# A change to a kernel

A Trainium2 kernel in raw Bass. Each change is traced through the code before it is run; then its result is given, and at the end why.

## The inputs

The reference program's inputs, by name, type and shape:

~~~text
x: float32 [128, 128, 128]
adj: float32 [128, 128, 128]
L0_gnn_epsilon: float32 []
L0_gnn_W1: float32 [128, 512]
L0_gnn_b1: float32 [512]
L0_gnn_rms_weight: float32 [512]
L0_gnn_W2: float32 [512, 128]
L0_gnn_b2: float32 [128]
L0_ffn_gate_w: float32 [128, 16]
L0_ffn_gate_b: float32 [16]
L0_ffn_w1: float32 [16, 128, 256]
L0_ffn_b1: float32 [16, 256]
L0_ffn_w2: float32 [16, 256, 128]
L0_ffn_b2: float32 [16, 128]
L0_ffn_gamma: float32 [128]
L0_ffn_beta: float32 [128]
~~~

## The kernel

This version passes the check below. Parts that the changes do not touch are left out, as marked.

~~~python
import concourse.bass as bass
from concourse import mybir
from contextlib import ExitStack
P = 128
NB = 128
GB = 4
NG = NB // GB
D = 128
H = 512
HC = H // P
E = 16
TOPK = 2
F = 256
FC = F // P
TOK = NB * P
ROW = D + 4
TILE = 256
TH = TILE // P
CAP = TOK + TILE
RING = 3
# ... lines 21 to 27 stand in the diff
SEGS = (2, 4, 6, 9, 12, 15, 18, 21, 25, FULL_AT)
NS = len(SEGS) + 2
LAG = 3
MIX_FROM = max(FIRST + 4 * min(c for c in SEGS if c > g) + E - 1 + LAG - 4 * g for g in range(FULL_AT))
MIXED = (NT - MIX_FROM) // GB
# ... lines 33 to 39 stand in the diff
LN_EPS = 1e-5
RMS_EPS = 1e-6
def gnn_moe(nc, x, adj_t, eps, w1, b1, rms_w, w2, b2, gate_w, gate_b, w_exp, w2_exp, b2_exp, gamma, beta, out):
    fp32, bf16, i32, u32 = mybir.dt.float32, mybir.dt.bfloat16, mybir.dt.int32, mybir.dt.uint32
    ALU, ACT, AX = mybir.AluOpType, mybir.ActivationFunctionType, mybir.AxisListType
    dispatched = nc.dram_tensor("dispatched", [(E + 1) * CAP, ROW], fp32, kind="Internal").ap()
    results = nc.dram_tensor("results", [NT * TILE, D], fp32, kind="Internal").ap()
# ... lines 47 to 49 left out
    with ctx:
        def sb(name, shape, dt=fp32):
            return ctx.enter_context(nc.sbuf_tensor(name, shape, dt))
# ... lines 53 to 60 left out
        before = sb("before", [P, P], bf16)
        iota_e = sb("iota_e", [P, E], i32)
        base_i = sb("base_i", [P, E], i32)
        base_e = sb("base_e", [P, E])
        iota_ti = sb("iota_ti", [P, 2], i32)
        iota_t = sb("iota_t", [P, 2])
        eps_sb = sb("eps_sb", [P, 1])
        w1_sb = sb("w1_sb", [P, H])
        w2_sb = sb("w2_sb", [P, HC, D])
        b1_sb = sb("b1_sb", [P, HC])
# ... lines 71 to 77 stand in the diff
        ln_eps4 = sb("ln_eps4", [P, 1])
        rms_eps = sb("rms_eps", [P, 1])
        gram = sb("gram", [P, D])
# ... lines 81 to 89 left out
        xs = sb("xs", [P, NB, D])
# ... lines 91 to 99 left out
        prod = sb("prod", [P, GB * P])
        rms_r = sb("rms_r", [GB, RING, P])
        rms_b = sb("rms_b", [P, RING, GB * P])
        rows = sb("rows", [P, RING, GB, TOPK, ROW])
# ... lines 104 to 113 left out
        slot_i = sb("slot_i", [P, RING, GB * TOPK], i32)
        slots = sb("slots", [P, NG, GB * TOPK])
        place = sb("place", [P, NG, GB * TOPK], i32)
        above_i = sb("above_i", [P, E], i32)
# ... lines 118 to 121 left out
        tot = sb("tot", [P, E])
        hist = sb("hist", [P, FULL_AT, GB, E], bf16)
        nt_i = sb("nt_i", [P, 2, NS, E], i32)
# ... lines 125 to 140 stand in the diff
        away = sb("away", [P, E])
        need = sb("need", [1, NS - 1], i32)
        need_f = sb("need_f", [1, 1])
        done_w = sb("done_w", [1, LAG])
        run2 = sb("run2", [P, 2, 3 * E])
        pick = sb("pick", [P, 2 * E])
        room = work[:, :, :, :].rearrange("p a b c -> p (a b c)")
# ... lines 148 to 151 left out
        table = sb("table", [1, NT + RING2, 3], i32)
        pad_row = sb("pad_row", [1, E], i32)
        pad = sb("pad", [P, TH, ROW])
        tin = sb("tin", [P, RING2, TH, ROW])
        wts = sb("wts", [P, RING2, WROW])
        w2_all = sb("w2_all", [P, FC, E * D])
        tut = sb("tut", [P, 2, TILE])
        hid = sb("hid", [P, 2, FC, TILE])
# ... lines 160 to 165 stand in the diff
        results_by_part = results.rearrange("(p a) d -> p a d", p=P)
        g3 = xn
        o3 = agg[:].rearrange("p k (j d) -> p k j d", d=D)
        bank = [ctx.enter_context(nc.psum_tensor(f"bank{k}", [P, 512], fp32)) for k in range(8)]
        h_ps, agg_ps, out_ps, q_ps, misc_ps = bank[0:4], bank[4], bank[5], bank[6], bank[7]
        tut_ps, hid_ps, exp_ps = bank[0:2], bank[2:4], bank[4:6]
# ... lines 172 to 233 left out
        b2_cut = sem("b2_cut")
# ... lines 235 to 243 left out
        padded = sem("padded")
        tin_in = ring_of("tin_in", RING2)
        wts_in = ring_of("wts_in", RING2)
# ... lines 247 to 254 left out
        t_out = sem("t_out")
        t_kept = ring_of("t_kept", RING2)
# ... lines 257 to 272 left out
        def count(i, n, per=1, each=RING):
            return per * n if i is None else i * (per * each) + per * n
        def has(i, g, n=NG):
            return i is not None or 0 <= g < n
        def pipeline(eng, step, first, lead, turns, last, each=RING):
            for t in range(first, lead):
                step(None, t)
            with eng.Fori(0, turns) as i:
                for k in range(each):
                    step(i, lead + k)
# ... lines 283 to 296 stand in the diff
                if turn < MIXED:
                    post_step(turn, (quarter,))
# ... lines 299 to 303 left out
        def pad_rows(r):
            return dispatched[bass.ds(r, TILE), :].rearrange("(p a) w -> p a w", a=TH)
        block = ctx.enter_context(nc.Block())
        @block.sync
        def _(sp):
            sp.dma_start(w1_sb[:], w1).then_inc(w1_in, 16)
            sp.dma_start(b1_sb[:], b1).then_inc(w1_in, 16)
            def step(i, t):
                g = t + 7
                if has(i, g):
                    k = g % RING
                    if g >= RING:
                        sp.wait_ge(bn_done[0], count(i, g - RING + 1))
                    b = count(i, g, GB)
                    sp.dma_start(xs[:, bass.ds(b, GB), :], x[:, bass.ds(b, GB), :]).then_inc(x_in[k], 16)
                g = t + 5
                if has(i, g):
                    k = g % RING
                    if g >= RING:
                        sp.wait_ge(agg_done, count(i, g - RING + 1))
                    sp.dma_start(adj_sb[:, k], adj_t[:, bass.ds(count(i, g, GB), GB), :]).then_inc(adj_in[k], 16)
                g = t + 1
                if has(i, g):
                    k = g % RING
                    sp.wait_ge(rb_out, count(i, g + 1))
                    sp.dma_start(r_row[k], rms_r[:, k, :]).then_inc(r_moved[k], 16)
                    sp.wait_ge(r_moved[k], count(i, g // RING + 1, 16, 1))
                    sp.dma_start(rms_b[:, k], r_row[k].rearrange("j n -> (j n)").partition_broadcast(P))\
                        .then_inc(rb_in[k], 16)
                if i is None and t == -5:
                    sp.dma_start(w2_sb[:], w2).then_inc(mid_in, 16)
                if i is None and t == 0:
                    sp.wait_ge(made2, N_MADE2)
                if has(i, t, NT * TILE // P // BLANK):
                    sp.dma_start(results_by_part[:, bass.ds(count(i, t, BLANK), BLANK), :], blank).then_inc(zeroed, 16)
            pipeline(sp, step, *P1)
            sp.wait_ge(b2_cut, 1)
            sp.dma_start(b2_split.rearrange("k (e d) -> e k d", d=D), b2e_part[:]).then_inc(b2_moved, 16)
            sp.wait_ge(b2_moved, 16)
# ... lines 343 to 381 stand in the diff
            for r in starts:
                sp.dma_start(pad_rows(r), pad[:]).then_inc(padded, 16)
            sp.wait_ge(table_done, 1)
            sp.wait_ge(kept_done, 1)
            def all_dispatched():
# ... lines 387 to 400 stand in the diff
                tile_step(None, t)
                turn, quarter = divmod(t - MIX_FROM, GB)
# ... lines 403 to 406 left out
            for k in range(RING):
                sp.wait_ge(stored[k], 16 * len(range(k, NG, RING)))
        @block.gpsimd
        def _(pool):
# ... lines 411 to 420 left out
            nc.gpsimd.memset(rows[:], 0.0).then_inc(ini2, 1)
            nc.gpsimd.memset(pad[:], 0.0).then_inc(ini2, 1)
            nc.gpsimd.memset(carry[:, 0], 0.0).then_inc(made2, 1)
            nc.gpsimd.iota(iota_e[:], pattern=[[1, E]], base=0, channel_multiplier=0).then_inc(made2, 1)
            nc.gpsimd.iota(base_i[:], pattern=[[CAP, E]], base=0, channel_multiplier=0).then_inc(made2, 1)
            nc.gpsimd.iota(above_i[:], pattern=[[CAP, E]], base=CAP, channel_multiplier=0).then_inc(made2, 1)
            nc.gpsimd.memset(tout[:], 0.0).then_inc(made2, 1)
# ... lines 428 to 431 left out
            for values, full, back in ((cap_t[:], CAP_T, (1 - E) * CAP_T), (jump[:, 1], 1, 1 - E)):
                nc.gpsimd.memset(values[:, :, 0:E - 1], float(full)).then_inc(made2, 1)
                nc.gpsimd.memset(values[:, 0:NS - 1, E - 1:E], float(back)).then_inc(made2, 1)
                nc.gpsimd.memset(values[:, NS - 1:NS, E - 1:E], float(full)).then_inc(made2, 1)
            nc.gpsimd.memset(hot[:], 0.0).then_inc(made2, 1)
            pool.wait_ge(made2, N_MADE2)
            def step(i, t):
                g = t - 3
                if has(i, g):
                    k = g % RING
                    pool.wait_ge(slot_done, count(i, g + 1))
                    pool.wait_ge(tanh_done, count(i, g + 1))
                    pool.nop(nofuse=True)
                    for n in range(GB * TOPK):
                        nc.gpsimd.indirect_dma_start(
                            dispatched, bass.IndirectOffsetOnAxis(slot_i[:, k, n:n + 1], 0),
                            rows[:, k, n // TOPK, n % TOPK, :], None).then_inc(scattered[k], 16)
# ... lines 449 to 451 left out
            _, needs = nc.values_load_multi_w_load_instructions(
                need[0:1, :], engines=[mybir.EngineType.Pool], min_val=FIRST, max_val=NT + LAG)
            for g in range(NG):
                if g == 0 or g in SEGS:
                    pool.wait_ge(t_out, needs[len([c for c in SEGS if c <= g])])
# ... lines 457 to 461 left out
                for n in range(GB * TOPK):
                    nc.gpsimd.indirect_dma_start(
                        moe_of(g)[:, n // TOPK, n % TOPK, :], None, results,
                        bass.IndirectOffsetOnAxis(place[:, g, n:n + 1], 0)).then_inc(moe_in[g % RINGM], 16)
        @block.tensor
        def _(pe):
# ... lines 468 to 482 left out
            def step(i, t):
# ... lines 484 to 572 left out
                if has(i, g):
                    pe.wait_ge(prod_done, count(i, g + 1))
                    for j in range(GB):
                        last = nc.tensor.matmul(q_ps[:, j:j + 1], prod[:, j * P:(j + 1) * P], ones_f[:],
                                                start=True, stop=True)
                    last.then_inc(ms_done, 1)
                if i is None and t == EARLY_STEP:
# ... lines 580 to 586 left out
                if has(i, g):
                    if i is None and g == 0:
# ... lines 589 to 594 left out
                if i is None and t == NG - 1:
# ... lines 596 to 600 left out
                    last.then_inc(past_done, 1)
            pipeline(pe, step, *P1[:3], NG)
# ... lines 603 to 609 stand in the diff
                if has(i, n, NT):
                    k = n % RING2
                    pe.wait_ge(tin_in[k], count(i, n // RING2 + 1, 16, 1))
                    if n >= 2:
                        pe.wait_ge(t_ut, count(i, n - 1, 1, RING2))
                    for a in range(TH):
                        last = nc.tensor.transpose(tut_ps[n % 2][:, a * P:(a + 1) * P], tin[:, k, a, 0:D],
                                                   ident[:])
                    last.then_inc(t_tr, 1)
                n = t
                if has(i, n, NT):
                    k = n % RING2
                    pe.wait_ge(wts_in[k], count(i, n // RING2 + 1, 16, 1))
                    pe.wait_ge(t_ut, count(i, n + 1, 1, RING2))
                    if n >= 2:
                        pe.wait_ge(t_relu, count(i, n - 1, 1, RING2))
                    for c in range(FC):
                        last = nc.tensor.matmul(hid_ps[n % 2][:, c * TILE:(c + 1) * TILE],
                                                wts[:, k, c * P:(c + 1) * P], tut[:, n % 2, :],
                                                start=True, stop=True)
                    last.then_inc(t_h, 1)
                n = t - 1
                if has(i, n, NT):
                    k = n % RING2
                    pe.wait_ge(t_relu, count(i, n + 1, 1, RING2))
                    if n >= 2:
                        pe.wait_ge(t_out, count(i, n - 1, 1, RING2))
                    nc.tensor.matmul(exp_ps[n % 2][:, 0:TH * D].rearrange("p (a d) -> p a d", d=D), ones_b[0:3, :],
                                     b2e[0:3, bass.ds(e, D)].unsqueeze(1).broadcast_to([3, TH, D]),
                                     start=True, stop=False)
                    for a in range(TH):
                        for c in range(FC):
                            last = nc.tensor.matmul(exp_ps[n % 2][:, a * D:(a + 1) * D],
                                                    hid[:, n % 2, c, a * P:(a + 1) * P],
                                                    w2_all[:, c, bass.ds(e, D)],
                                                    start=False, stop=(a == TH - 1 and c == FC - 1))
                    last.then_inc(t_o, 1)
            step(None, NG)
# ... lines 648 to 653 left out
            tile_step(None, -1)
            tile_step(None, 0)
            step(None, NG + 1)
            tile_step(None, 1)
            step(None, NG + 2)
            tile_step(None, 2)
            pe.wait_ge(carry_done, NG)
            pe.wait_ge(slote_done, NG)
            pe.wait_ge(ms_out, NG)
            for j in range(GB):
# ... lines 664 to 683 stand in the diff
            act.dma_start(rms_sb[:], rms_w).then_inc(eps_in, 16)
            act.dma_start(gw_sb[:], gate_w).then_inc(mid_in, 16)
            act.dma_start(b2_sb[:], b2.partition_broadcast(P)).then_inc(mid_in, 16)
            act.dma_start(gb_sb[:], gate_b.partition_broadcast(P)).then_inc(mid_in, 16)
            act.dma_start(b2e_sb[:], b2_exp).then_inc(late_in, 16)
            act.dma_start(gamma_sb[:], gamma.partition_broadcast(P)).then_inc(late_in, 16)
# ... lines 690 to 696 stand in the diff
                    nc.scalar.activation(sd[:, 0, g % RING, :], bn[:, 0, g % RING, :, 2], ACT.Sqrt,
                                         bias=ln_eps[:, 0:1], scale=1.0 / D).then_inc(sd_done[0], 1)
# ... lines 699 to 708 left out
                if i is None and 2 <= t < 2 + FC:
# ... lines 710 to 717 left out
                if has(i, g):
                    k = g % RING
                    if i is None and g == 0:
# ... lines 721 to 725 left out
                    for j in range(GB):
                        last = nc.scalar.activation(
                            rows[:, k, j, :, 0:D],
                            xs[:, bass.ds(count(i, g, GB) + j, 1), :].broadcast_to([P, TOPK, D]),
# ... lines 730 to 736 left out
                if has(i, g):
# ... lines 738 to 742 left out
                    for j in range(GB):
                        last = nc.scalar.activation(
                            xn[:, k, j, :],
# ... lines 746 to 751 stand in the diff
                    nc.scalar.activation(ut[:], misc_ps[:, :], ACT.Copy).then_inc(ut_out, 1)
                def half_gap(g):
                    act.wait_ge(gap_done, count(i, g + 1))
                    gap = rows[:, g % RING, :, :, D + 1:D + 2].rearrange("p j c o -> p (j c o)")
# ... lines 756 to 766 left out
            pipeline(act, step, *P1[:3], NG)
            def tile_step(i, t):
                n = t
                if has(i, n, NT):
                    k = n % RING2
                    if n >= 2:
                        act.wait_ge(t_o, count(i, n - 1, 1, RING2))
                    act.wait_ge(t_h, count(i, n + 1, 1, RING2))
                    for c in range(FC):
                        last = nc.scalar.activation(
                            hid[:, n % 2, c, :], hid_ps[n % 2][:, c * TILE:(c + 1) * TILE], ACT.Relu,
# ... lines 778 to 795 stand in the diff
                    if half == 0:
                        if g >= RING:
# ... lines 798 to 824 left out
        def _(dve):
            n = [0]
            def link(ins):
                n[0] += 1
                ins.then_inc(tab, 1)
                dve.wait_ge(tab, n[0])
# ... lines 831 to 849 left out
            def setup_tiles():
# ... lines 851 to 855 left out
                link(nc.vector.tensor_copy(iota_ef[:], iota_e[:]))
                link(nc.vector.tensor_copy(b2e_part[:, 0], b2e_sb[:]))
                link(nc.vector.tensor_tensor(b2e_rest[:, 0], b2e_sb[:], b2e_part[:, 0], ALU.subtract))
                link(nc.vector.tensor_copy(b2e_part[:, 1], b2e_rest[:, 0]))
                link(nc.vector.tensor_tensor(b2e_rest[:, 1], b2e_rest[:, 0], b2e_part[:, 1], ALU.subtract))
                nc.vector.tensor_copy(b2e_part[:, 2], b2e_rest[:, 1]).then_inc(b2_cut, 1)
            def tiles_of(totals, s, n, more):
                link(nc.vector.tensor_scalar(nt_i[:, 0, s:s + n, :], totals, float(more), None, ALU.add))
                link(nc.vector.tensor_single_scalar(nt_i[:, 1, s:s + n, :], nt_i[:, 0, s:s + n, :],
                                                    TILE.bit_length() - 1, op=ALU.arith_shift_right))
            def running_sum(s, n):
                for step in range(4):
                    a, b = run[:, step % 2, s:s + n, :], run[:, (step + 1) % 2, s:s + n, :]
# ... lines 869 to 883 stand in the diff
                    link(nc.vector.tensor_scalar(nt_e[:, 0, 0], early_c[:, 0], float(TILE - 1), None, ALU.add))
                    link(nc.vector.tensor_scalar(nt_e[:, 0, 1], early_c[:, 1], 0.0, None, ALU.add))
                    link(nc.vector.tensor_single_scalar(nt_e[:, 1], nt_e[:, 0], TILE.bit_length() - 1,
                                                        op=ALU.arith_shift_right))
                    link(nc.vector.tensor_copy(nt_ef[:], nt_e[:, 1]))
                if part == 1:
                    link(nc.vector.tensor_tensor(pick[:, 0:E], full, ceil, ALU.min))
                    link(nc.vector.tensor_tensor(pick[:, E:], full, pick[:, 0:E], ALU.subtract))
                    link(nc.vector.tensor_copy(run2[:, 0, E:], pick[:]))
                for step in {1: (0,), 2: (1, 2, 3, 4)}.get(part, ()):
                    a, b = run2[:, step % 2], run2[:, (step + 1) % 2]
                    link(nc.vector.tensor_tensor(b[:, E:], a[:, E:], a[:, E - (1 << step):3 * E - (1 << step)], ALU.add))
                if part == 3:
                    link(nc.vector.scalar_tensor_tensor(out=fill[:], in0=pick[:], scalar=float(FIRST),
                                                        in1=run2[:, 1, E:], op0=ALU.add, op1=ALU.subtract))
                    link(nc.vector.scalar_tensor_tensor(out=fill[:], in0=fill[:], scalar=0.0, in1=pick[:],
                                                        op0=ALU.max, op1=ALU.min))
                    link(nc.vector.tensor_tensor(upto_t[:, 1, :], fill[:, 0:E], fill[:, E:], ALU.add))
                    link(nc.vector.tensor_copy(run[:, 0, NS - 1, E // 2:], upto_t[:, 1, :]))
# ... lines 903 to 916 stand in the diff
            def tiles_by_then():
                dve.wait_ge(past_done, 1)
                past = q_ps[:, 0:FULL_AT * E].rearrange("p (s e) -> p s e", e=E)
                for first, step, n, at in ((0, 2, 3, 0), (6, 3, 5, 3), (21, 4, 2, 8)):
                    link(nc.vector.tensor_scalar(
                        nt_i[:, 0, at:at + n],
                        past[:, first:first + step * n].rearrange("p (b c) e -> p b c e", c=step)[:, :, step - 1],
                        float(TILE - 1), None, ALU.add))
# ... lines 925 to 936 stand in the diff
            def statistics(ln, i, g):
                for q in range(GB // 2):
                    last = pair_statistics(ln, g % RING, q, xs[:, bass.ds(count(i, g, GB) + 2 * q, 2), :])
# ... lines 940 to 950 left out
            def step(i, t):
                if i is None and t == -4:
                    setup_gram()
                if i is None and t == -1:
                    setup_out()
# ... lines 956 to 961 stand in the diff
                    dve.wait_ge(cleared, 3)
                g = t - 3
                if has(i, g):
                    k = g % RING
                    dve.wait_ge(lg_done, count(i, g + 1))
                    nc.vector.tensor_tensor(lgs[:], misc_ps[:, 0:GB * E].rearrange("p (j e) -> p j e", e=E),
                                            gb_sb[:, :].unsqueeze(1).broadcast_to([P, GB, E]), ALU.add)\
# ... lines 969 to 979 left out
                    nc.vector.tensor_tensor(rows[:, k, :, 0, D + 1:D + 2], top_v[:, :, 0:1], top_v[:, :, 1:2],
                                            ALU.subtract)
                    nc.vector.tensor_tensor(rows[:, k, :, 1, D + 1:D + 2], top_v[:, :, 1:2], top_v[:, :, 0:1],
                                            ALU.subtract).then_inc(gap_done, 1)
                    dve.wait_ge(topi_done, count(i, g + 1))
                    nc.vector.tensor_tensor(
                        hot[:], iota_e[:, :].unsqueeze(1).unsqueeze(1).broadcast_to([P, GB, TOPK, E]),
                        top_i[:, :, 0:TOPK].unsqueeze(3).broadcast_to([P, GB, TOPK, E]), ALU.is_equal)\
# ... lines 988 to 1071 left out
                if has(i, g):
                    dve.wait_ge(ms_done, count(i, g + 1))
                    if i is None and t == EARLY_STEP:
# ... lines 1075 to 1079 left out
                if i is None and EARLY_STEP < t < NG:
                    early_tiles(t - EARLY_STEP - 1)
            pipeline(dve, step, *P1[:3], NG)
            over = prod[:].rearrange("p (n e) -> p n e", e=E)
            of_entries = lambda a: a.unsqueeze(1).broadcast_to([P, PG * GB * TOPK, E])
            def places(i, c):
                groups = bass.ds(count(i, c, PG, 1), PG)
                own = slots[:, groups, :].rearrange("p g n -> p (g n)")
                link_p = count(i, 3 * c, 1, 3)
                nc.vector.tensor_tensor(over, own.unsqueeze(2).broadcast_to([P, PG * GB * TOPK, E]), of_entries(above[:]),
# ... lines 1090 to 1097 left out
            def totals():
                dve.wait_ge(tot_done, 1)
                link(nc.vector.tensor_copy(tot[:], misc_ps[:, 0:E]))
# ... lines 1101 to 1117 stand in the diff
                link(nc.vector.tensor_scalar(t_r[:], t_r[:], float(TILE), None, ALU.mult))
                link(nc.vector.tensor_tensor(t_n[:, 0], t_r[:].unsqueeze(2).broadcast_to([P, 2, E]),
                                             above[:].unsqueeze(1).broadcast_to([P, 2, E]), ALU.is_ge))
# ... lines 1121 to 1131 stand in the diff
                nc.vector.tensor_copy(table[:, RING2:, 2], misc_ps[0:1, 0:NT]).then_inc(kept_done, 1)
            def tile_step(i, t):
                n = t + 1
                if has(i, n, NT):
                    dve.wait_ge(t_tr, count(i, n + 1, 1, RING2))
                    if n >= 2:
                        dve.wait_ge(t_h, count(i, n - 1, 1, RING2))
                    nc.vector.tensor_copy(tut[:, n % 2, :], tut_ps[n % 2][:, 0:TILE]).then_inc(t_ut, 1)
                n = t - 1
                if has(i, n, NT):
# ... lines 1142 to 1164 stand in the diff
                    dve.wait_ge(t_kept[(n - LAG) % RING2], 16 * ((n - LAG) // RING2 + 1))
                    nc.vector.memset(done_w[:, n - NT:n - NT + 1], 0.0).then_inc(t_out, 1)
                if i is None and t in PLACES_AT:
# ... lines 1168 to 1188 stand in the diff
                    dve.wait_ge(p_sd, g + 1)
                    nc.vector.reciprocal(rs[:, 0, k], sd[:, 0, k, :]).then_inc(p_rs, 1)
# ... lines 1191 to 1205 left out
            def weigh(g):
                if 0 <= g < NG:
                    k = g % RING
                    dve.wait_ge(p_n, g + 1)
                    nc.vector.tensor_tensor(g3[:, k], n3[:, k],
                                            gamma_sb[:, :].unsqueeze(1).broadcast_to([P, GB, D]), ALU.mult)\
# ... lines 1212 to 1241 left out
def kernel(**inputs):
# ... lines 1243 to 1247 left out
    w_exp = np.concatenate([
# ... lines 1249 to 1269 left out
~~~

## The check

Each version is built for the chip and then run in the instruction-level simulator with its race detector on. The run must end, and the outputs must be finite and agree with the reference within bounds. A version can fail by a data race, a semaphore race, a deadlock, NaN or inf, wrong values, a read of memory that it has not written, or a refusal by the build. The simulator fills memory that was never written with NaN and refuses most reads of bytes that still belong to an earlier tile. The race detector takes semaphore waits and drains, with what follows from them, as order. Queue order serves between TensorE's matmuls and transposes, except in the row-tile case below; on another engine it does not order a compute instruction's write after an earlier compute instruction's read, whatever the distance. It also counts as data races, when nothing orders them, two engines on one PSUM bank and 32-partition quadrant, reads included; two matmuls from different row tiles of one tiling mode into one bank and quadrant; and two Pool instructions in which different Q7 cores both read or both write the same 16 partitions, the cores being counted from each operand's start partition. A wait on an engine's compute instruction covers its earlier compute instructions. Most reads of SBUF or PSUM bytes last written under another tensor's name are refused, padding included.

## Change 1, to the kernel above

~~~diff
--- before.py
+++ after.py
@@ -21,7 +21,8 @@
 RING2 = 6
 NT = TOK * TOPK // TILE + E - 1
 CAP_T = CAP // TILE
-FIRST = 10
+FIRST = 15
+EARLY = 2 * RING2
 EARLY_AT = 22
 EARLY_STEP = EARLY_AT + 3
 FULL_AT = 29
@@ -33,7 +34,7 @@
 RINGM = 9
 BLANK = 11
 PG = 4
-PLACES_AT = (6, 38, 52, 64, 76, 88, 100)
+PLACES_AT = (EARLY, 38, 52, 64, 76, 88, 100)
 ROOM_M = 6
 NQ = NS * E
 WROW = F + FC
@@ -71,7 +72,6 @@
         rms_sb = sb("rms_sb", [P, HC])
         b2_sb = sb("b2_sb", [P, D])
         b2e_sb = sb("b2e_sb", [E, D])
-        b2e_rest = sb("b2e_rest", [E, 2, D])
         b2e_part = sb("b2e_part", [E, 3, D], bf16)
         b2e = sb("b2e", [3, E * D], bf16)
         ln_eps = sb("ln_eps", [P, 1])
@@ -125,16 +125,17 @@
         nt_f = sb("nt_f", [P, NS - 1, E])
         upto_t = sb("upto_t", [P, NS + 1, E])
         run = sb("run", [P, 2, NS, E // 2 + E])
+        b2e_rest = run[0:E].rearrange("p q s e -> p (q s e)")[:, 0:2 * D].rearrange("p (q d) -> p q d", q=2)
         sum_t = sb("sum_t", [P, NS])
         end_t = sb("end_t", [P, NS, E])
         jump = sb("jump", [P, 2, NS, E])
         cap_t = sb("cap_t", [P, NS, E])
         fill = sb("fill", [P, 2 * E])
         iota_ef = sb("iota_ef", [P, E])
-        f_m = sb("f_m", [1, 2, RING2, E])
-        f_s = sb("f_s", [1, 2, RING2])
-        f_r = sb("f_r", [1, RING2])
-        first_table = sb("first_table", [1, RING2, 2], i32)
+        f_m = prod[0:1, 0:2 * EARLY * E].rearrange("p (q t e) -> p q t e", q=2, e=E)
+        f_s = sb("f_s", [1, 2, EARLY])
+        f_r = sb("f_r", [1, EARLY])
+        first_table = sb("first_table", [1, EARLY, 2], i32)
         early_c = sb("early_c", [P, 2, E])
         nt_e = sb("nt_e", [P, 2, 2, E], i32)
         nt_ef = sb("nt_ef", [P, 2, E])
@@ -160,6 +161,7 @@
         w1t_sb = hid[:, 0].rearrange("p c n -> p (c n)").rearrange("p (c d) -> p c d", d=D)
         gate = sb("gate", [P, 2, TH])
         tout = sb("tout", [P, RING2, TH, D])
+        tout_first = room[:, 0:RING2 * TILE].rearrange("p (k a d) -> p k a d", a=TH, d=D)
         more_room = rows[:].rearrange("p k b c w -> p (k b c w)")
         n3 = adj_sb
         blank = tout[:].rearrange("p k a d -> p (k a) d")[:, 0:BLANK]
@@ -283,14 +285,14 @@
             for t in range(lead + turns * each, last):
                 step(None, t)
         P1 = (-7, 7, (NG - 7 - 7) // RING, NG + 3)
-        P2 = (-1, 7, (NB - 2) // RING2, NT + 1)
+        P2 = (EARLY, EARLY + 1, (NT - EARLY) // RING2, NT + 1)
         def moe_of(g):
             k = g % RINGM
             part, k = (room, k) if k < ROOM_M else (more_room, k - ROOM_M)
             n = GB * TOPK * D
             return part[:, k * n:(k + 1) * n].rearrange("p (j c d) -> p j c d", j=GB, c=TOPK)
         def tiles_and_groups(eng, tile_step, post_step, tail_step):
-            pipeline(eng, tile_step, RING2, 2 * RING2 + 1, NG // RING2 - 1, MIX_FROM, RING2)
+            pipeline(eng, tile_step, EARLY, EARLY + 1, (NG - 1) // RING2, MIX_FROM, RING2)
             for t in range(MIX_FROM, NT + 1 + LAG):
                 tile_step(None, t)
                 turn, quarter = divmod(t - MIX_FROM, GB)
@@ -343,39 +345,45 @@
             sp.dma_start(b2e[:], b2_split).then_inc(b2_in, 16)
             sp.wait_ge(made2, N_MADE2)
             sp.dma_start(pad_rows(E * CAP), pad[:]).then_inc(padded, 16)
-            def tile_step(i, t, entries=table, ahead=None):
+            def places_of(entries, at, hi, lo=0):
+                _, got = nc.values_load_multi_w_load_instructions(
+                    entries[0:1, bass.ds(at, 1), lo:hi].rearrange("p t q -> p (t q)"),
+                    engines=[mybir.EngineType.SP], min_val=0, max_val=E * CAP,
+                    skip_runtime_bounds_check_because="the table holds rows of the tile list alone")
+                return got
+            def tile_load(n, row, of_w):
+                k = n % RING2
+                r = nc.s_assert_within(row, 0, E * CAP, skip_runtime_bounds_check_because="clamped in the tile list")
+                w = nc.s_assert_within(of_w, 0, (E - 1) * P,
+                                       skip_runtime_bounds_check_because="clamped in the tile list")
+                sp.dma_start(tin[:, k], dispatched[bass.ds(r, TILE), :].rearrange("(a p) w -> p a w", p=P))\
+                    .then_inc(tin_in[k], 16)
+                sp.dma_start(wts[:, k], w_exp[bass.ds(w, P), :]).then_inc(wts_in[k], 16)
+            def tile_store(n, row, of_tile):
+                d = nc.s_assert_within(row, 0, (NT - 1) * TILE,
+                                       skip_runtime_bounds_check_because="tiles lie densely there")
+                sp.dma_start(results[bass.ds(d, TILE), :].rearrange("(a p) d -> p a d", p=P), of_tile)\
+                    .then_inc(t_kept[n % RING2], 16)
+            def tile_step(i, t, ahead=None):
                 n = t + 4
-                at = count(i, n, 1, RING2)
                 loads, keeps = has(i, n, NT), has(i, n - RING2, NT)
                 if loads or keeps:
-                    k = n % RING2
-                    lo, hi = 0 if loads else 2, 3 if keeps else 2
-                    _, got = nc.values_load_multi_w_load_instructions(
-                        entries[0:1, bass.ds(at, 1), lo:hi].rearrange("p t q -> p (t q)"),
-                        engines=[mybir.EngineType.SP], min_val=0, max_val=E * CAP,
-                        skip_runtime_bounds_check_because="the table holds rows of the tile list alone")
+                    got = places_of(table, count(i, n, 1, RING2), 3 if keeps else 2, 0 if loads else 2)
                     if keeps:
                         sp.wait_ge(t_out, count(i, n - RING2 + 1, 1, RING2))
-                        d = nc.s_assert_within(got[-1], 0, (NT - 1) * TILE,
-                                               skip_runtime_bounds_check_because="tiles lie densely there")
-                        sp.dma_start(results[bass.ds(d, TILE), :].rearrange("(a p) d -> p a d", p=P), tout[:, k])\
-                            .then_inc(t_kept[k], 16)
+                        tile_store(n, got[-1], tout[:, n % RING2])
                     if ahead is not None:
                         ahead()
                     if loads:
-                        r = nc.s_assert_within(got[0], 0, E * CAP,
-                                                skip_runtime_bounds_check_because="clamped in the tile list")
-                        w = nc.s_assert_within(got[1], 0, (E - 1) * P,
-                                                skip_runtime_bounds_check_because="clamped in the tile list")
-                        sp.dma_start(tin[:, k], dispatched[bass.ds(r, TILE), :].rearrange("(a p) w -> p a w", p=P))\
-                            .then_inc(tin_in[k], 16)
-                        sp.dma_start(wts[:, k], w_exp[bass.ds(w, P), :]).then_inc(wts_in[k], 16)
+                        tile_load(n, got[0], got[1])
             sp.wait_ge(zeroed, NT * TILE // P // BLANK * 16)
             sp.wait_ge(first_done, 1)
             for k in range(RING):
                 sp.wait_ge(scattered[k], 16 * GB * TOPK * len(range(k, EARLY_AT, RING)))
-            for n in range(RING2):
-                tile_step(None, n - 4, entries=first_table)
+            for n in range(EARLY):
+                if n >= RING2:
+                    sp.wait_ge(t_out, n - RING2 + 1)
+                tile_load(n, *places_of(first_table, n, 2))
             sp.wait_ge(pad_done, 1)
             _, starts = nc.values_load_multi_w_load_instructions(
                 pad_row[0:1, 0:E // 2], engines=[mybir.EngineType.SP], min_val=0, max_val=E * CAP)
@@ -387,14 +395,17 @@
                 sp.wait_ge(padded, 16 * (E + 1))
                 for k in range(RING):
                     sp.wait_ge(scattered[k], 16 * GB * TOPK * len(range(k, NG, RING)))
-            for n in range(RING2, FIRST):
+            for n in range(EARLY, FIRST):
                 tile_step(None, n - 4)
+            for n in range(RING2):
+                sp.wait_ge(t_out, n + 1)
+                tile_store(n, places_of(table, n + RING2, 3, 2)[0], tout_first[:, n])
             tile_step(None, FIRST - 4, ahead=all_dispatched)
             def store(g):
                 if 0 <= g < NG:
                     sp.wait_ge(p_o, g + 1)
                     sp.dma_start(out[:, g * GB:(g + 1) * GB, :], o3[:, g % RING]).then_inc(stored[g % RING], 16)
-            lead = RING2 + 1
+            lead = EARLY + 1
             turns = (MIX_FROM - lead) // RING2
             pipeline(sp, tile_step, FIRST - 3, lead, turns, MIX_FROM, RING2)
             for t in range(MIX_FROM, NT + RING2 - 4):
@@ -603,7 +614,7 @@
             def tile_step(i, t):
                 n = t - 1
                 if has(i, n, NT):
-                    listed = first_table if i is None and n < RING2 else table
+                    listed = first_table if i is None and n < EARLY else table
                     e = pe.value_load(listed[0:1, bass.ds(count(i, n, 1, RING2), 1), 1], min_val=0,
                                       max_val=(E - 1) * D)
                 n = t + 1
@@ -664,20 +675,22 @@
                 last = nc.tensor.matmul(misc_ps[:, 0:E], ones_b[:], carry[:, NG % RING, j, :],
                                         start=(j == 0), stop=(j == GB - 1))
             last.then_inc(tot_done, 1)
-            tile_step(None, 3)
-            tile_step(None, 4)
+            for t in range(3, 9):
+                tile_step(None, t)
             pe.wait_ge(cols_done, 1)
             for q in range(2):
                 nc.tensor.transpose(q_ps[0:1, q * (P + E):q * (P + E) + P], t_c[:, q, 0:1], ident[:])
                 last = nc.tensor.transpose(q_ps[0:1, q * (P + E) + P:(q + 1) * (P + E)], t_c[0:E, q, 1:2],
                                            ident[0:E, 0:E])
             last.then_inc(rows_done, 1)
+            tile_step(None, 9)
             pe.wait_ge(back_done, 1)
             nc.tensor.transpose(misc_ps[0:1, 0:P], t_c[:, 2, 0:1], ident[:])
             nc.tensor.transpose(misc_ps[0:1, P:P + E], t_c[0:E, 2, 1:2], ident[0:E, 0:E]).then_inc(rows_done, 1)
-            tile_step(None, 5)
+            tile_step(None, 10)
+            tile_step(None, 11)
             pe.wait_ge(table_done, 1)
-            pipeline(pe, tile_step, RING2, P2[1], P2[2], P2[3], RING2)
+            pipeline(pe, tile_step, *P2, RING2)
         @block.scalar
         def _(act):
             act.dma_start(eps_sb[:], eps.partition_broadcast(P)).then_inc(eps_in, 16)
@@ -690,7 +703,7 @@
             act.dma_start(beta_sb[:], beta.partition_broadcast(P)).then_inc(late_in, 16)
             act.wait_ge(made, N_MADE)
             act.wait_ge(eps_in, 32)
-            def step(i, t):
+            def step(i, t, ahead_of_ut=None):
                 g = t + 3
                 if has(i, g):
                     act.wait_ge(bn_done[0], count(i, g + 1))
@@ -746,6 +759,8 @@
                             xs[:, bass.ds(count(i, g, GB) + j, 1), :].rearrange("p o d -> p (o d)"),
                             ACT.Identity, bias=nb[:, 0, k, j:j + 1], scale=rs[:, 0, k, j:j + 1])
                     last.then_inc(xn_done, 1)
+                if ahead_of_ut is not None:
+                    ahead_of_ut()
                 g = t - 2
                 if has(i, g):
                     act.wait_ge(ut_done, count(i, g + 1))
@@ -778,18 +793,19 @@
                             bias=wts[:, k, F + c:F + c + 1], scale=2.0)
                     last.then_inc(t_relu, 1)
             step(None, NG)
-            tile_step(None, 0)
-            step(None, NG + 1)
+            step(None, NG + 1, ahead_of_ut=lambda: tile_step(None, 0))
             tile_step(None, 1)
             step(None, NG + 2)
-            for t in range(2, 5):
+            for t in range(2, 7):
                 tile_step(None, t)
             act.wait_ge(pad_done, 1)
             _, starts = nc.values_load_multi_w_load_instructions(
                 pad_row[0:1, E // 2:E], engines=[mybir.EngineType.Activation], min_val=0, max_val=E * CAP)
-            for r in starts:
-                act.dma_start(pad_rows(r), pad[:]).then_inc(padded, 16)
-            tile_step(None, 5)
+            for t in range(7, 11):
+                for r in starts[2 * (t - 7):2 * (t - 6)]:
+                    act.dma_start(pad_rows(r), pad[:]).then_inc(padded, 16)
+                tile_step(None, t)
+            tile_step(None, 11)
             def normalise(g, half):
                 if 0 <= g < NG:
                     k = g % RING
@@ -869,15 +885,17 @@
                     link(nc.vector.tensor_tensor(b[:, :, E // 2:], a[:, :, E // 2:],
                                                  a[:, :, E // 2 - (1 << step):E // 2 + E - (1 << step)], ALU.add))
             flat = lambda a: a.rearrange("p s e -> p (s e)")
-            def segments(s, n):
-                link(nc.vector.tensor_tensor(run[:, 0, s:s + n, E // 2:], upto_t[:, s + 1:s + 1 + n, :],
-                                             upto_t[:, s:s + n, :], ALU.subtract))
-                running_sum(s, n)
-                link(nc.vector.tensor_tensor(end_t[:, s:s + n, :], run[:, 0, s:s + n, E // 2:],
-                                             sum_t[:, s:s + n].unsqueeze(2).broadcast_to([P, n, E]), ALU.add))
-                link(nc.vector.tensor_tensor(flat(jump[:, 0, s:s + n]), flat(upto_t[:])[:, s * E + 1:(s + n) * E + 1],
-                                             flat(upto_t[:])[:, (s + 1) * E:(s + n + 1) * E], ALU.subtract))
-                link(nc.vector.tensor_tensor(jump[:, 0, s:s + n], jump[:, 0, s:s + n], cap_t[:, s:s + n], ALU.add))
+            def segments(part):
+                if part == 0:
+                    link(nc.vector.tensor_tensor(run[:, 0, :, E // 2:], upto_t[:, 1:NS + 1, :], upto_t[:, 0:NS, :],
+                                                 ALU.subtract))
+                    running_sum(0, NS)
+                if part == 1:
+                    link(nc.vector.tensor_tensor(end_t[:], run[:, 0, :, E // 2:],
+                                                 sum_t[:].unsqueeze(2).broadcast_to([P, NS, E]), ALU.add))
+                    link(nc.vector.tensor_tensor(flat(jump[:, 0]), flat(upto_t[:])[:, 1:NS * E + 1],
+                                                 flat(upto_t[:])[:, E:(NS + 1) * E], ALU.subtract))
+                    link(nc.vector.tensor_tensor(jump[:, 0], jump[:, 0], cap_t[:], ALU.add))
             def early_tiles(part):
                 ceil, full = nt_ef[:, 0], nt_ef[:, 1]
                 if part == 0:
@@ -903,14 +921,14 @@
                 if part == 4:
                     running_sum(NS - 1, 1)
                 if part == 5:
-                    across = lambda a: a.unsqueeze(1).broadcast_to([1, RING2, E])
+                    across = lambda a: a.unsqueeze(1).broadcast_to([1, EARLY, E])
                     link(nc.vector.tensor_scalar(away[:], upto_t[:, 1, :], -1.0, float(CAP_T), ALU.mult, ALU.add))
                     link(nc.vector.tensor_tensor(f_m[:, 0], across(run[0:1, 0, NS - 1, E // 2:]),
-                                                 iota_ef[0:1, 0:RING2].unsqueeze(2).broadcast_to([1, RING2, E]),
+                                                 iota_ef[0:1, 0:EARLY].unsqueeze(2).broadcast_to([1, EARLY, E]),
                                                  ALU.is_le))
                     link(nc.vector.tensor_tensor(f_m[:, 1], f_m[:, 0], across(away[0:1, :]), ALU.mult))
                     link(nc.vector.tensor_reduce(f_s[:], f_m[:], axis=AX.X, op=ALU.add))
-                    link(nc.vector.tensor_tensor(f_r[:], f_s[:, 1, :], iota_ef[0:1, 0:RING2], ALU.add))
+                    link(nc.vector.tensor_tensor(f_r[:], f_s[:, 1, :], iota_ef[0:1, 0:EARLY], ALU.add))
                     link(nc.vector.tensor_scalar(first_table[:, :, 0], f_r[:], float(TILE), None, ALU.mult))
                     nc.vector.tensor_scalar(first_table[:, :, 1], f_s[:, 0, :], float(P), None, ALU.mult)\
                         .then_inc(first_done, 1)
@@ -925,12 +943,11 @@
                 link(nc.vector.tensor_single_scalar(nt_i[:, 1, 0:NS - 2], nt_i[:, 0, 0:NS - 2],
                                                     TILE.bit_length() - 1, op=ALU.arith_shift_right))
                 link(nc.vector.tensor_copy(nt_f[:, 0:NS - 2], nt_i[:, 1, 0:NS - 2, :]))
-            def lists_of_tiles():
+            def ends_of_lists():
                 link(nc.vector.tensor_tensor(upto_t[:, 2:NS, :], nt_f[:, 0:NS - 2, :],
                                              upto_t[:, 1:2, :].broadcast_to([P, NS - 2, E]), ALU.max))
                 link(nc.vector.tensor_reduce(sum_t[:], upto_t[:, 0:NS, :], axis=AX.X, op=ALU.add))
                 nc.vector.tensor_scalar(need[:, 0:NS - 2], sum_t[0:1, 2:NS], float(LAG), None, ALU.add).then_inc(need_done, 1)
-                segments(0, NS - 1)
             def pair_statistics(ln, k, q, rows_of_two):
                 return nc.vector.bn_stats(bn[:, ln, k, 2 * q:2 * q + 2, :].rearrange("p j s -> p (j s)"),
                                           rows_of_two.rearrange("p j d -> p d j"))
@@ -956,6 +973,7 @@
                 if i is None and t == 1:
                     setup_tiles()
                 if i is None and t == 2:
+                    dve.wait_ge(b2_cut, 1)
                     nc.vector.memset(run[:], 0.0).then_inc(cleared, 1)
                     nc.vector.memset(upto_t[:, 0, :], 0.0).then_inc(cleared, 1)
                     nc.vector.memset(run2[:], 0.0).then_inc(cleared, 1)
@@ -1101,17 +1119,19 @@
                 nc.vector.tensor_tensor(pad_row[:], base_e[0:1, :], tot[0:1, :], ALU.add).then_inc(pad_done, 1)
                 tiles_of(tot[:].unsqueeze(1), NS - 1, 1, TILE - 1)
                 link(nc.vector.tensor_copy(upto_t[:, NS, :], nt_i[:, 1, NS - 1, :]))
-                segments(NS - 1, 1)
+            def table_sums():
                 for kind in range(2):
                     for half in range(2):
                         link(nc.vector.scalar_tensor_tensor(out=t_m[:, kind, half], in0=flat(end_t[:]),
                                                             scalar=iota_t[:, half:half + 1], in1=flat(jump[:, kind]),
                                                             op0=ALU.is_le, op1=ALU.mult))
+            def table_columns():
                 link(nc.vector.tensor_reduce(t_s[:], t_m[:], axis=AX.X, op=ALU.add))
                 link(nc.vector.tensor_tensor(t_r[:], t_s[:, 0], iota_t[:], ALU.add))
                 link(nc.vector.tensor_scalar(t_c[:, 0], t_r[:], float(TILE), float(E * CAP), ALU.mult, ALU.min))
                 nc.vector.tensor_scalar(t_c[:, 1], t_s[:, 1], float(E - 1), float(P), ALU.min, ALU.mult)\
                     .then_inc(cols_done, 1)
+            def ways_back():
                 link(nc.vector.tensor_scalar(closer[:], upto_t[:, NS, :], float(-CAP_T), float(TILE), ALU.add, ALU.mult))
                 link(nc.vector.scalar_tensor_tensor(out=closer[:, E - 1:E], in0=upto_t[:, NS, 0:1], scalar=float(-TILE),
                                                     in1=closer[:, E - 1:E], op0=ALU.mult, op1=ALU.add))
@@ -1121,11 +1141,12 @@
                 link(nc.vector.tensor_tensor(t_n[:, 1], t_n[:, 0], closer[:].unsqueeze(1).broadcast_to([P, 2, E]), ALU.mult))
                 link(nc.vector.tensor_reduce(t_c[:, 2], t_n[:, 1], axis=AX.X, op=ALU.add))
                 nc.vector.tensor_tensor(t_c[:, 2], t_c[:, 2], t_r[:], ALU.add).then_inc(back_done, 1)
-            def tables():
+            def table_kept():
                 dve.wait_ge(rows_done, 1)
                 found = q_ps[0:1, 0:2 * (P + E)].rearrange("p (q t) -> p q t", q=2)
                 nc.vector.tensor_copy(table[:, 0:NT, 0:2].rearrange("p t q -> p q t"), found[:, :, 0:NT])\
                     .then_inc(table_done, 1)
+            def ways_back_kept():
                 link(nc.vector.tensor_reduce(need_f[:], upto_t[0:1, NS, :], axis=AX.X, op=ALU.add))
                 nc.vector.tensor_scalar(need[:, NS - 2:], need_f[:], float(LAG), None, ALU.add).then_inc(need_done, 1)
                 dve.wait_ge(rows_done, 2)
@@ -1142,23 +1163,24 @@
                     k = n % RING2
                     nc.vector.tensor_scalar(gate[:, n % 2], tin[:, k, :, D + 1], 0.5, 0.5, ALU.mult, ALU.add)\
                         .then_inc(t_gate, 1)
-                b = t - 7
+                b = t - EARLY - 1
                 if has(i, b, NG):
                     xb = xs[:, bass.ds(count(i, b, GB, RING2), GB), :]
                     nc.vector.tensor_tensor(xb, xb, beta_sb[:, :].unsqueeze(1).broadcast_to([P, GB, D]), ALU.add)\
                         .then_inc(beta_in, 1)
                 if has(i, n, NT):
-                    if i is None and n == RING2:
-                        for k in range(RING2 - LAG):
-                            dve.wait_ge(t_kept[k], 16)
+                    if i is None and n == EARLY:
+                        for k in range(RING2):
+                            dve.wait_ge(t_kept[k], 16 * len(range(k, EARLY - LAG, RING2)))
                         k = n % RING2
-                    if n >= RING2:
+                    if i is not None or n >= EARLY:
                         dve.wait_ge(t_kept[(n - LAG) % RING2], count(i, (n - LAG) // RING2 + 1, 16, 1))
                     dve.wait_ge(t_o, count(i, n + 1, 1, RING2))
                     dve.wait_ge(t_gate, count(i, n + 1, 1, RING2))
+                    into = tout_first if i is None and n < RING2 else tout
                     for a in range(TH):
                         last = nc.vector.scalar_tensor_tensor(
-                            out=tout[:, k, a, :], in0=exp_ps[n % 2][:, a * D:(a + 1) * D],
+                            out=into[:, k, a, :], in0=exp_ps[n % 2][:, a * D:(a + 1) * D],
                             scalar=gate[:, n % 2, a:a + 1], in1=tin[:, k, a, 0:D], op0=ALU.mult, op1=ALU.add)
                     last.then_inc(t_out, 1)
                 elif i is None and NT <= n < NT + LAG:
@@ -1168,21 +1190,33 @@
                     places(None, 1 + PLACES_AT.index(t))
             step(None, NG)
             tile_step(None, -1)
+            tile_step(None, 0)
             step(None, NG + 1)
-            tile_step(None, 0)
-            tiles_by_then()
             tile_step(None, 1)
             step(None, NG + 2)
             tile_step(None, 2)
-            lists_of_tiles()
+            tiles_by_then()
             tile_step(None, 3)
             totals()
-            tables()
+            tile_step(None, 4)
+            ends_of_lists()
+            tile_step(None, 5)
+            segments(0)
+            tile_step(None, 6)
+            segments(1)
+            table_sums()
+            tile_step(None, 7)
+            table_columns()
+            tile_step(None, 8)
+            ways_back()
+            tile_step(None, 9)
+            table_kept()
+            tile_step(None, 10)
+            ways_back_kept()
             dve.wait_ge(u_done, NG)
             dve.wait_ge(slots_done, NG)
-            tile_step(None, 4)
             places(None, 0)
-            tile_step(None, 5)
+            tile_step(None, 11)
             def scale(g):
                 if 0 <= g < NG:
                     k = g % RING
~~~

### Trace

1. Hunks in order.
- Constants: `FIRST` 10 to 15, new `EARLY` = 12, `PLACES_AT[0]` 6 to 12.
- Buffers: `b2e_rest` becomes a view of `run`, `f_m` a view of `prod`; `f_s`, `f_r` and `first_table` grow to 12 entries; `tout_first` is a view of `room`.
- Loops: `P2` and `tiles_and_groups` start at 12 with lead 13.
- SP: `tile_load`/`tile_store` split out, 12 early loads, tiles 0 to 5 stored late from `tout_first`, semaphores `t_out`, `t_kept`.
- PE: `first_table` below 12; tile steps 3 to 11 around the table transposes on `q_ps` and `misc_ps`.
- ACT: tile step 0 ahead of `ut`; pad DMAs two per tile.
- DVE: table work cut into pieces between tile steps; `b2_cut` wait; `beta` group index `t - EARLY - 1`; `t_kept` waits and `into` changed.

2. Constants. `NT` = 143, `NG` = 32, `NS` = 12, `CAP_T` = 65. `MIX_FROM` = 15 + 16 + 15 + 3 = 49, `MIXED` = 94 // 4 = 23. For DVE and ACT: t = 12 alone, then 5 turns of 6 covering t = 13..42, then 43..48. The beta index `b = t - 13` covers 0..29 in the loop and 30, 31 after it: every group once. PE: t = 12, 21 turns over 13..138, then 139..143. The counts close.

3. `b2e_rest` needs 256 elements of `run`'s 2·12·24 = 576 per partition, on 16 partitions, under `run`'s own name. Its last reader increments `b2_cut`; `dve.wait_ge(b2_cut, 1)` precedes the `run` memset. Closed.

4. `f_m` uses 2·12·16 = 384 of `prod`'s 512 elements on partition 0. Can PE still be reading `prod`? `early_tiles(5)` runs at t = 25 + 1 + 5 = 31, after the last `dve.wait_ge(ms_done, count(i, g + 1))`, at t = 29 (g = 31), and PE's `last.then_inc(ms_done, 1)` is on the final reader of the group. The writes to `f_m` and its reads are linked. `iota_ef[0:1, 0:EARLY]` is 12 of 16 entries. Closed.

5. SP loads. Tiles 0..5 load at once; tile 6 waits `t_out` >= 1 and tile 11 waits >= 6, so each `tin` slot is released by the output of tile n-6. Tiles 12, 13, 14 wait `t_out` >= 7, 8, 9 and store tiles 6, 7, 8 from `tout[0..2]`. Then tiles 0..5 are stored from `tout_first`, with destinations in table rows 6..11. At n = 15, tile 9 is stored after `t_out` >= 10. Each tile is stored exactly once, and `t_kept[0]` collects tiles 6, 0, 12, 18 and so on.

6. Is there a cycle? DVE `totals()` comes after tile step 3 and needs `tot_done`, which PE gives after its step 2. PE waits `cols_done` after step 8, and DVE gives it after its step 7. PE step 9 precedes its `back_done` wait; DVE gives `back_done` before its step 9. DVE step 10 needs transpose 11, made at PE step 10. DVE `ways_back_kept()` follows and releases SP for tile 12, which PE step 11 takes. ACT issues its last pads before its own step 10. No cycle appears.

7. PSUM. `tiles_by_then()` reads `q_ps` before DVE raises `cols_done`, and PE writes `q_ps` after that wait. `totals()` reads `misc_ps` before `back_done`, and PE writes it again after that wait. The table copies wait `rows_done` 1 and 2. Closed.

8. `tout` reuse on DVE. The section follows `n = t - 1`. Tiles 0..5 go to `tout_first`, tiles 6..11 to `tout[0..5]`, tile 12 back to `tout[0]`. Who tells DVE that the store of tile 6 has read `tout[0]`? The steady wait at tile n is for the store of tile n-3: `dve.wait_ge(t_kept[(n - LAG) % RING2], count(i, (n - LAG) // RING2 + 1, 16, 1))`. The store of n-6 is covered by the wait made three tiles earlier. Tiles 12, 13 and 14 have no such earlier wait: at n = 9, 10, 11 with `i` None the condition `i is not None or n >= EARLY` is false. For them there is the one-off block `if i is None and n == EARLY:`.

9. Does that block run? n = 12 means t = 13. `pipeline(eng, tile_step, EARLY, EARLY + 1, ...)` calls `step(None, t)` only for `range(12, 13)`, so t = 12 and n = 11. t = 13 is the first step in `Fori`, where `i` is a loop value. After the loop `i` is None again from t = 43, n = 42. The explicit calls end at `tile_step(None, 11)`, n = 10. So `i is None and n == EARLY` never holds, and the block is never emitted. Before the change the range began at 6 with lead 13, so t = 7, n = 6 had `i` None and the block was emitted.

10. What remains at tile 12, turn i = 0: the wait is `t_kept[3]` >= 32, completions of tiles 3 and 9. DVE then writes `tout[0]`, which the store of tile 6 reads and whose completion is on `t_kept[0]`. Tile 13 adds `t_kept[4]` >= 32 before writing `tout[1]` (tile 7), tile 14 `t_kept[5]` before `tout[2]` (tile 8). The first DVE wait on `t_kept[0]` is at tile 15, >= 48.

11. Can another chain cover it? The store of tile 9 was issued after that of tile 6 on the SP queue, but the Trainium skill's DMA page says completion is not FIFO per issuing engine and names the DMA's own semaphore as the order available. Its strong-ordering remark for semaphore writes concerns one SDMA engine and is not a semaphore wait by DVE on that store. SP's printed code waits for no `t_kept` before issuing tile 9's store, and PE's and ACT's printed tile waits use `tin_in`, `wts_in`, `t_ut`, `t_relu`, `t_out`, `t_h`, `t_o`. Nothing printed orders the read of `tout[0]` before the write.

12. `tout_first` against the later gathers into `room`: need is at least 15 + `LAG` = 18, so `t_out` >= 18 covers DVE waits through tile 17, which include `t_kept[0..2]` >= 48 and `t_kept[3..5]` >= 32. Tiles 0..5 are stored by then. Other users of `work` and the aliases near lines 148 to 151 are left out, so nothing is concluded on them.

13. Weighing. Table rows, counts, PSUM turns and the engine order hold, and no deadlock shows. The fault is structural: the start-up waits for the stores of tiles 6, 7 and 8 vanish because their step now lies inside the dynamic loop. The expected first report is a DVE write to `tout[0]` unordered with the DMA read of the store of tile 6. The remaining doubt is whether the detector lets a later DMA of one queue stand for earlier ones.

Verdict before the run: it fails with a data race (chance of passing: 12 in 100).

### Result

The version deadlocked.

~~~text
DeadlockException: Deadlock detected!
simulate(): machine quiescent with 10 timeline(s) still parked — deadlock:
  Core 0: DVE waits for an instruction of its own.
  The program has branches, so an instruction said to be still to come may never run.
  Core 0: DVE is stuck at I-10534 (TensorTensor, kernel.py:1110): over_done (Sem221) is 7 and must be >= 10. DVE I-10534 (TensorTensor, kernel.py:1110) would add 1, but DVE is stuck at it; 13 more instructions would add to it.
  Core 0: PE is stuck at I-6619 (EventSemaphore, just before kernel.py:638): t_ut (Sem203) is 54 and must be >= 55. DVE I-10541 (TensorCopy, kernel.py:1160) would add 1, but comes 4 instructions after I-10534, where DVE is stuck; 88 more instructions would add to it.
  Core 0: PL is stuck at I-3978 (EventSemaphore, just before kernel.py:474): place_done (Sem169) is 2 and must be >= 3. DVE I-10538 (TensorTensor, kernel.py:1114) would add 1, but comes 2 instructions after I-10534, where DVE is stuck; 4 more instructions would add to it.
  Core 0: ACT is stuck at I-7966 (Activation, kernel.py:791): t_h (Sem204) is 54 and must be >= 55. PE I-6372 (Matmult, kernel.py:638) adds 1 on each pass of its loop, and
~~~

## Trying a fix

DVE waits for itself: `over_done` is 7 and must be >= 10. `places(None, c)` starts its waits from 3c. Calls 0 and 1 give 6; the first instruction of the next gives 7, yet it waits for 10, so c is 3. Call 2 was skipped. It stands at t = 38, but `(NG - 1) // RING2` = 5 turns put t = 13..42 into `Fori`, where `i is None` fails; the old 4 turns ended at 36. Pool's `place_done` 2 and PE's `t_ut` 54 follow from it. The ACT line is cut off. Call 2 needs an unrolled step: 43 is the first, and the loop stays as changed. The block at `n == EARLY` slips likewise, as steps 9 and 10 found. It moves to tile 11, for `t_kept[0..2]` alone: on `t_kept[3]`, 16 could mix the stores of tiles 3 and 9.

~~~diff
--- before.py
+++ after.py
@@ -35,5 +35,5 @@
 BLANK = 11
 PG = 4
-PLACES_AT = (EARLY, 38, 52, 64, 76, 88, 100)
+PLACES_AT = (EARLY, 43, 52, 64, 76, 88, 100)
 ROOM_M = 6
 NQ = NS * E
@@ -1170,6 +1170,6 @@
                         .then_inc(beta_in, 1)
                 if has(i, n, NT):
-                    if i is None and n == EARLY:
-                        for k in range(RING2):
+                    if i is None and n == EARLY - 1:
+                        for k in range(RING2 - LAG):
                             dve.wait_ge(t_kept[k], 16 * len(range(k, EARLY - LAG, RING2)))
                         k = n % RING2
~~~

Steps 12 and 43 are both unrolled, so all eight `places` calls come in order. At tile 11 DVE has raised `t_out` to 11, and the stores of tiles 0, 1, 2, 6, 7 and 8 need at most 9, so waiting for 32 closes no cycle; the next store on `t_kept[0]` needs `t_out` >= 13. From tile 12 on the steady waits cover `t_kept[3..5]`. The remaining risk is a race hidden by the deadlock, likely around `room` in left-out lines. Chance of passing: 80 in 100.

The patched version passed the check.

The run confirms that `over_done` is met with the third chunk at step 43, and that the moved block closes no cycle. That cures the deadlock; the patched version was not run on a chip. The block was never tested alone. Likely it adds more order than needed: the order within the DMA rings, which step 11 set aside, may already cover those reads. Tile 11's output now waits for six stores. The forecast's race around `room` was a guess at left-out lines.

## Why change 1 failed

The rule comes from `if i is None and t in PLACES_AT`: a listed turn works only where Python unrolls the step, and the absolute counts of later `places` calls assume that every earlier one was emitted. Before the change, NG // RING2 - 1 turns from t = 13 left turn 38 unrolled, which protected the guard. A chip would hang too (not run): the Trainium skill's page on debugging hangs lists an unsatisfiable semaphore wait as a cause.

The trace in hindsight. Step 2 went wrong. It computed the loop's t = 13..42, then closed with "The counts close" after checking only the beta index and the PE's range of turns. Step 1 had reduced the list to `PLACES_AT[0]`, and nobody tested the other entries, although their guard is printed. Step 9 found this very mechanism for another guard and did not carry it over. Step 6 looked for a cycle only in the start-up steps, so step 13's "no deadlock shows" was too wide.

Steps 8 and 9 rightly saw that `if i is None and n == EARLY:` is never emitted. No run reported the race that step 13 expected from it; the patched version moved the block, so its pass does not test that race.

Step 11 dismissed an order too quickly. Within one queue of one DMA engine, a later packet's write comes after an earlier packet's read. The stores have one shape and one issuing queue, so they likely use the same rings. The completion of tile 9's store, counted by `t_kept[3]` >= 32, then likely covers the read of `tout[0]` by tile 6's store. The Trainium skill's DMA page gives its non-FIFO example for DMAs with unequal engine counts.

To carry over. When a change moves the bounds of a dynamic loop, test every entry of every list and every constant guarded by `i is None` against the new range. Guarded work whose turn falls inside the loop is silently not emitted, and later absolute semaphore counts that include its increments may never be met.
